# A change to a kernel

A Trainium2 kernel in raw Bass. Each change is traced through the code before it is run; then its result is given, and at the end why.

## The kernel

This version passes the check below. Lines that stand in the diff are not repeated here, as marked.

~~~python
from contextlib import ExitStack
import concourse.bass as bass
from concourse import mybir
F32 = mybir.dt.float32
F32R = mybir.dt.float32r
I32 = mybir.dt.int32
ALU = mybir.AluOpType
ACT = mybir.ActivationFunctionType
AX_X = mybir.AxisListType.X
P = 128
# ... lines 11 to 16 stand in the diff
    DFF = w1.shape[1]
    NK = D // P
    NJ = S // P
    NT = B * NJ
    NF = DFF // P
    TOP = S // 8
    SLOTS = B * TOP
    PER_EXPERT = VOCAB // E
    assert (NK, NJ, SLOTS) == (2, 2, P)
    x_tiles = x.rearrange("b (j p) d -> p (b j) d", p=P)
    out_tiles = out.rearrange("b (j p) d -> p (b j) d", p=P)
    wT_tiles = wT.rearrange("e (k p) r -> e p k r", p=P)
    w1_tiles = w1.rearrange("(k p) f -> p k f", p=P)
    w2_tiles = w2.rearrange("(f p) d -> p f d", p=P)
    with ExitStack() as ctx:
        def sb(name, shape, dt=F32):
            return ctx.enter_context(nc.sbuf_tensor(name, shape, dt))
        def psum(name, shape):
            return ctx.enter_context(nc.psum_tensor(name, shape, F32))
        def sem(name):
            return ctx.enter_context(nc.semaphore(name))
        x_in = sb("x_in", [P, NT, D])
        tok = sb("tok", [P, NT], I32)
        wT_in = sb("wT_in", [P, E, NK, D])
        w1_in = sb("w1_in", [P, NK, DFF])
        w2_in = sb("w2_in", [P, NF, D])
        wr_all = sb("wr_all", [P, D])
        br_all = sb("br_all", [P, 1])
# ... lines 45 to 51 stand in the diff
        minus_half = sb("minus_half", [P, NT])
        at_least = sb("at_least", [P, E + 1, NT])
        mask = sb("mask", [P, E, NT])
        w_hi = sb("w_hi", [P, E, NK, D], F32R)
        w_lo = sb("w_lo", [P, E, NK, D], F32R)
        stats = sb("stats", [P, NT, 6])
# ... lines 58 to 63 stand in the diff
        silu = sb("silu", [P, 2, NK, S])
        gu = sb("gu", [P, E, NK, S])
        gu_hi = sb("gu_hi", [P, E, NK, S], F32R)
        gu_lo = sb("gu_lo", [P, E, NK, S], F32R)
        x1 = sb("x1", [P, NT, D])
        stats2 = sb("stats2", [P, NJ, 6])
# ... lines 70 to 109 stand in the diff
        d_wr = sem("d_wr")
        d_b = sem("d_b")
        d_w1 = sem("d_w1")
        d_w2 = sem("d_w2")
        d_out = sem("d_out")
        s_iota = sem("s_iota")
        s_const = sem("s_const")
        s_half = sem("s_half")
        s_geq = sem("s_geq")
        s_mask = sem("s_mask")
        s_whi = sem("s_whi")
        s_wlo = [sem(f"s_wlo{e}") for e in range(E)]
        s_stats = sem("s_stats")
        s_mean = sem("s_mean")
        s_veps = sem("s_veps")
        s_rstd = sem("s_rstd")
        s_xn = sem("s_xn")
        s_xTps = sem("s_xTps")
        s_xhi = sem("s_xhi")
        s_xlo = sem("s_xlo")
        s_h = sem("s_h")
        s_silu = sem("s_silu")
        s_gu = sem("s_gu")
        s_ghi = sem("s_ghi")
        s_glo = sem("s_glo")
        s_y = sem("s_y")
        s_x1 = sem("s_x1")
        s_stats2 = sem("s_stats2")
        s_mean2 = sem("s_mean2")
        s_veps2 = sem("s_veps2")
        s_rstd2 = sem("s_rstd2")
        s_xn2 = sem("s_xn2")
        s_base = sem("s_base")
        s_logit = sem("s_logit")
# ... lines 144 to 152 stand in the diff
        s_gather = sem("s_gather")
# ... lines 154 to 162 stand in the diff
        s_g = sem("s_g")
        s_ffn = sem("s_ffn")
# ... lines 165 to 171 stand in the diff
        block = ctx.enter_context(nc.Block())
        @block.sync
        def _(sp):
            sp.dma_start(x_in[:, 0:NJ, :], x_tiles[:, 0:NJ, :]).then_inc(d_x[0], 16)
            sp.dma_start(wT_in[:, 1], wT_tiles[1]).then_inc(d_wT[1], 16)
            sp.dma_start(tok[:, :], tokens).then_inc(d_tok, 16)
            sp.dma_start(x_in[:, NJ:2 * NJ, :], x_tiles[:, NJ:2 * NJ, :]).then_inc(d_x[1], 16)
            sp.dma_start(wT_in[:, 3], wT_tiles[3]).then_inc(d_wT[3], 16)
            sp.dma_start(br_all[:, :], br.partition_broadcast(P)).then_inc(d_wr, 16)
            sp.dma_start(wr_all[:, :], wr.partition_broadcast(P)).then_inc(d_wr, 16)
            for b in range(2, B):
                sp.dma_start(x_in[:, NJ * b:NJ * b + NJ, :], x_tiles[:, NJ * b:NJ * b + NJ, :]).then_inc(d_x[b], 16)
            sp.dma_start(b1_cols[:, :], b1).then_inc(d_b, 16)
            sp.dma_start(b2_row[:, :], b2).then_inc(d_b, 16)
# ... lines 186 to 192 stand in the diff
        def _(pe):
            def transpose_xn(b):
                pe.wait_ge(s_xn, b + 1)
                wait(pe, s_xlo, b)
                for k in range(NK):
                    for j in range(NJ):
                        mm = pe.transpose(xT_ps[:, k, P * j:P * j + P], xn[:, j, P * k:P * k + P], ident[:, :])
                mm.then_inc(s_xTps, 1)
            def layer1(b, e):
                u = E * b + e
                pe.wait_ge(s_xlo, b + 1)
                if isinstance(b, int) and b == 0:
                    pe.wait_ge(s_wlo[e], 1)
                wait(pe, s_gu, u - 1)
                for f in range(NK):
                    rows = slice(P * f, P * f + P)
                    n = 0
                    for k in range(NK):
                        for w, v in ((w_hi, xT_hi), (w_hi, xT_lo), (w_lo, xT_hi)):
                            mm = pe.matmul(h_ps[e % 2][:, f, :], w[:, e, k, rows], v[:, b, k, :],
                                           start=(n == 0), stop=(n == 3 * NK - 1))
                            n += 1
                mm.then_inc(s_h, 1)
            def layer2(b, e):
                u = E * b + e
                pe.wait_ge(s_glo, u + 1)
                wait(pe, s_x1, NJ * (u - 1))
                for j in range(NJ):
                    cols = slice(P * j, P * j + P)
                    n = 0
                    for k in range(NK):
                        for g, w in ((gu_hi, w_hi), (gu_hi, w_lo), (gu_lo, w_hi)):
                            mm = pe.matmul(y_ps[e % 2][:, j, :], g[:, e, k, cols], w[:, e, k, :],
                                           start=(n == 0), stop=(n == 3 * NK - 1))
# ... lines 227 to 249 stand in the diff
                if not last:
                    transpose_xn(b + 1)
                layer1(b, 3)
                layer2(b, 1)
                if not last:
                    layer1(b + 1, 0)
                if not first:
                    logit_row(b - 1)
                layer2(b, 2)
# ... lines 259 to 266 stand in the diff
            layer1(0, 1)
            pe.wait_ge(s_const, 3)
            batch(0, first=True)
# ... lines 270 to 308 stand in the diff
            act.dma_start(wT_in[:, 2], wT_tiles[2]).then_inc(d_wT[2], 16)
            act.preload_act_table(ACT.Silu)
            def split_w(e):
                act.wait_ge(d_wT[e], 16)
                act.activation(w_hi[:, e], wT_in[:, e], ACT.Copy).then_inc(s_whi, 1)
# ... lines 314 to 372 stand in the diff
            pool.memset(minus_half[:, :], -0.5).then_inc(s_half, 1)
            def inverse_root(variance, shifted_var, target, shifted_signal, signal, count):
                pool.tensor_scalar(shifted_var, variance, EPS, None, ALU.add).then_inc(shifted_signal, 1)
                pool.wait_ge(shifted_signal, count)
                pool.tensor_tensor(target, shifted_var, minus_half[:, 0:target.shape[1]], ALU.pow).then_inc(signal, 1)
            def rstd_x(tiles, count):
                pool.wait_ge(s_mean, count)
                inverse_root(mean_var[:, tiles, 1], var_eps[:, tiles], rstd[:, tiles], s_veps, s_rstd, count)
            def rstd_x1(b):
                pool.wait_ge(s_mean2, b + 1)
                wait(pool, s_xn2, b)
                inverse_root(mean_var2[:, :, 1], var_eps2[:, :], rstd2[:, :], s_veps2, s_rstd2, b + 1)
            def split_w(e):
                pool.wait_ge(s_whi, e + 1)
                pool.tensor_tensor(w_lo[:, e], wT_in[:, e], w_hi[:, e].bitcast(F32), ALU.subtract).then_inc(s_wlo[e], 1)
            def low_part(b, e):
                u = E * b + e
                pool.wait_ge(s_ghi, u + 1)
                pool.tensor_tensor(gu_lo[:, e], gu[:, e], gu_hi[:, e].bitcast(F32),
# ... lines 392 to 398 stand in the diff
                    rstd_x1(b - 1)
                low_part(b, 2)
                low_part(b, 3)
                if not first:
                    add_base(b - 1)
                if not last:
                    low_part(b + 1, 0)
                    low_part(b + 1, 1)
            pool.wait_ge(s_half, 1)
            rstd_x(slice(0, NJ), 1)
# ... lines 409 to 415 stand in the diff
            for b in range(1, B - 1):
                batch(b)
            batch(B - 1, last=True)
            rstd_x1(B - 1)
            add_base(B - 1)
        @block.vector
        def _(dve):
            def statistics(source, st, mv, tiles, signal_st, count, signal):
                for j, t in enumerate(tiles):
                    dve.bn_stats(st[:, j, :], source[:, t, :]).then_inc(signal_st, 1)
                dve.wait_ge(signal_st, count)
                for j, t in enumerate(tiles):
                    aggr = dve.bn_aggr(mv[:, j, :], st[:, j, :])
                aggr.then_inc(signal, 1)
            def stats_x1(b):
                wait(dve, s_mean2, b)
                wait(dve, s_xn2, b)
                wait(dve, s_veps2, b)
# ... lines 434 to 441 stand in the diff
                                          ALU.subtract, ALU.mult)
# ... lines 443 to 462 stand in the diff
            def gate(b, e):
                u = E * b + e
                dve.wait_ge(s_silu, u + 1)
                wait(dve, s_glo, u - E + 1)
                dve.tensor_tensor(gu[:, e], silu[:, e % 2], h_ps[e % 2][:, :, :], ALU.mult).then_inc(s_gu, 1)
            def accumulate(b, e):
                u = E * b + e
                dve.wait_ge(s_y, u + 1)
                for j in range(NJ):
                    t = NJ * b + j
                    if e > 0:
                        dve.wait_ge(s_x1, NJ * (u - 1) + j + 1)
# ... lines 475 to 534 stand in the diff
            dve.tensor_scalar(ident[:, :], col_minus_row[:, 0:P], 0.0, None, ALU.is_equal).then_inc(s_const, 1)
            split_w(1)
            normalise_x(0)
            dve.memset(at_least[:, 0, :], 1.0).then_inc(s_geq, 1)
            dve.memset(at_least[:, E, :], 0.0).then_inc(s_geq, 1)
            dve.wait_ge(d_tok, 16)
            for e in range(1, E):
                dve.tensor_scalar(at_least[:, e, :], tok[:, :], float(e * PER_EXPERT), None,
                                  ALU.is_ge).then_inc(s_geq, 1)
            split_x(0)
            dve.wait_ge(s_geq, E + 1)
            dve.tensor_tensor(mask[:, :, :], at_least[:, 0:E, :], at_least[:, 1:E + 1, :],
                              ALU.subtract).then_inc(s_mask, 1)
            for b in range(1, B):
# ... lines 549 to 563 stand in the diff
            batch(B - 1, last=True)
# ... lines 565 to 601 stand in the diff
    from concourse.bass_utils import run_bass_kernel_spmd
    B, S, D = x.shape
    flat = np.ascontiguousarray
    arrays = {
        "x": flat(x),
        "tokens": flat(np.asarray(itok_BxS_13_99985).reshape(-1, P).T),
        "wT": flat(np.asarray(ctx_2048).transpose(0, 2, 1)),
        "wr": flat(np.asarray(L0_ffn_Wr).reshape(D)),
        "br": flat(L0_ffn_br),
        "w1": flat(L0_ffn_W1),
        "b1": flat(np.asarray(L0_ffn_b1).reshape(-1, P).T),
        "w2": flat(L0_ffn_W2),
        "b2": flat(np.asarray(L0_ffn_b2).reshape(1, D)),
    }
    nc = bacc.Bacc("TRN2", target_bir_lowering=False, num_devices=1)
    args = [nc.dram_tensor(f"in_{n}", a.shape, mybir.dt.from_np(a.dtype), kind="ExternalInput").ap()
            for n, a in arrays.items()]
    args.append(nc.dram_tensor("out", (B, S, D), F32, kind="ExternalOutput").ap())
    fused_layers(nc, *args)
    r = run_bass_kernel_spmd(nc, [{f"in_{n}": a for n, a in arrays.items()}], core_ids=[0])
    return r.results[0]["out"]
~~~

## The check

Each version is built for the chip and then run in the instruction-level simulator with its race detector on. The run must end, and the outputs must be finite and agree with the reference within bounds. A version can fail by a data race, a semaphore race, a deadlock, NaN or inf, wrong values, a read of memory that it has not written, or a refusal by the build. The simulator fills memory that was never written with NaN and refuses most reads of bytes that still belong to an earlier tile. The race detector takes semaphore waits and drains, with what follows from them, as order. Queue order serves between TensorE's matmuls and transposes, except in the row-tile case below; on another engine it does not order a compute instruction's write after an earlier compute instruction's read, whatever the distance. It also counts as data races, when nothing orders them, two engines on one PSUM bank and 32-partition quadrant, reads included; two matmuls from different row tiles of one tiling mode into one bank and quadrant; and two Pool instructions in which different Q7 cores both read or both write the same 16 partitions, the cores being counted from each operand's start partition. A wait on an engine's compute instruction covers its earlier compute instructions. Most reads of SBUF or PSUM bytes last written under another tensor's name are refused, padding included.

## Change 1, to the kernel above

~~~diff
--- before.py
+++ after.py
@@ -11,6 +11,8 @@
 VOCAB = 12500
 EPS = 1e-5
 NOT_CHOSEN = 1000.0
+WARM_START = 30
+WARM_RANK = 14
 def fused_layers(nc, x, tokens, wT, wr, br, w1, b1, w2, b2, out):
     B, S, D = x.shape
     E = wT.shape[0]
@@ -45,7 +47,10 @@
         b1_cols = sb("b1_cols", [P, NF])
         b2_row = sb("b2_row", [1, D])
         col_minus_row = sb("col_minus_row", [P, S], I32)
-        slot_of_batch = sb("slot_of_batch", [P, B, SLOTS], I32)
+        slot_iota = sb("slot_iota", [P, B, SLOTS], I32)
+        slot_of_batch = sb("slot_of_batch", [P, B, SLOTS])
+        same_batch = sb("same_batch", [P, SLOTS])
+        warm = sb("warm", [P, 2 * S], mybir.dt.bfloat16)
         ident = sb("ident", [P, P])
         earlier = sb("earlier", [P, NJ, S])
         ones = sb("ones", [P, P])
@@ -58,6 +63,7 @@
         mean_var = sb("mean_var", [P, NT, 2])
         var_eps = sb("var_eps", [P, NT])
         rstd = sb("rstd", [P, NT])
+        minus_mean = sb("minus_mean", [P, NT])
         xn = sb("xn", [P, NJ, D])
         xT_hi = sb("xT_hi", [P, B, NK, S], F32R)
         xT_lo = sb("xT_lo", [P, B, NK, S], F32R)
@@ -70,40 +76,38 @@
         mean_var2 = sb("mean_var2", [P, NJ, 2])
         var_eps2 = sb("var_eps2", [P, NJ])
         rstd2 = sb("rstd2", [P, NJ])
-        xn2 = sb("xn2", [P, NJ, D])
+        xn2 = sb("xn2", [P, NT, D])
         base = sb("base", [P, NT, D])
         product = sb("product", [P, NJ, D])
         logits = sb("logits", [P, NT])
         diag = sb("diag", [P, NJ, P])
-        above = sb("above", [P, NJ])
-        tied = sb("tied", [P, NJ])
+        above = sb("above", [P, NT])
+        tied = sb("tied", [P, NT])
         scratch_above = sb("scratch_above", [P, NJ, S])
         scratch_tied = sb("scratch_tied", [P, NJ, S])
-        rank = sb("rank", [P, NT])
-        slot_rank = sb("slot_rank", [P, NJ])
-        select = sb("select", [P, NJ, SLOTS])
+        select = sb("select", [P, NT, SLOTS])
         selectT = sb("selectT", [P, NT, P], F32R)
         top_logit = sb("top_logit", [P, B])
         shifted = sb("shifted", [P, NT])
-        expo = sb("expo", [P, NT])
-        expo_top = sb("expo_top", [P, NT])
-        expo_sum = sb("expo_sum", [P, B])
-        expo_inv = sb("expo_inv", [P, B])
-        weight = sb("weight", [P, NT])
+        expo = sb("expo", [P, 1])
+        expo_inv = sb("expo_inv", [P, 1])
+        weight = sb("weight", [P, 1])
         fxT = sb("fxT", [P, NK, SLOTS])
         gT = sb("gT", [P, NF, SLOTS])
-        ffn = sb("ffn", [P, D])
         ffn_hi = sb("ffn_hi", [P, D], F32R)
         ffn_lo = sb("ffn_lo", [P, D], F32R)
         result = sb("result", [P, NT, D])
         h_ps = [psum(f"h_ps{i}", [P, NK, S]) for i in range(2)]
         y_ps = [psum(f"y_ps{i}", [P, NJ, D]) for i in range(2)]
         xT_ps = psum("xT_ps", [P, NK, S])
-        logit_ps = psum("logit_ps", [P, S])
-        fxT_ps = psum("fxT_ps", [P, 2 * NK, SLOTS])
+        logit_ps = psum("logit_ps", [P, 2 * S])
+        fx_ps = psum("fx_ps", [P, 2 * S])
+        fxT_ps = fx_ps[:, 0:NK * SLOTS].rearrange("p (k s) -> p k s", k=NK)
+        shift_ps = fx_ps[:, NK * SLOTS:NK * SLOTS + 1]
         selT_ps = psum("selT_ps", [P, 4, P])
-        ffn_ps = logit_ps
-        sum_ps = xT_ps[:, 0, 0:NT]
+        ffn_ps = logit_ps[:, 0:D]
+        sum_ps = logit_ps[:, D:D + 1]
+        out_ps = [h_ps[0], h_ps[1], y_ps[0], y_ps[1]]
         d_x = [sem(f"d_x{b}") for b in range(B)]
         d_tok = sem("d_tok")
         d_wT = [sem(f"d_wT{e}") for e in range(E)]
@@ -144,9 +148,7 @@
         s_diag = sem("s_diag")
         s_lrow = sem("s_lrow")
         s_count = sem("s_count")
-        s_rank = sem("s_rank")
         s_top = sem("s_top")
-        s_srank = sem("s_srank")
         s_select = sem("s_select")
         s_selT = sem("s_selT")
         s_selTsb = sem("s_selTsb")
@@ -154,9 +156,7 @@
         s_fx = sem("s_fx")
         s_shift = sem("s_shift")
         s_exp = sem("s_exp")
-        s_etop = sem("s_etop")
         s_sum = sem("s_sum")
-        s_esum = sem("s_esum")
         s_einv = sem("s_einv")
         s_weight = sem("s_weight")
         s_hid = sem("s_hid")
@@ -165,7 +165,15 @@
         s_fhi = sem("s_fhi")
         s_flo = sem("s_flo")
         s_add = sem("s_add")
+        s_warm = sem("s_warm")
+        s_slots = sem("s_slots")
+        s_same = sem("s_same")
+        s_same0 = sem("s_same0")
+        s_mmean = sem("s_mmean")
+        s_gathered = sem("s_gathered")
+        s_shifted = sem("s_shifted")
         s_res = sem("s_res")
+        s_res_act = sem("s_res_act")
         def wait(eng, semaphore, value):
             if not isinstance(value, int) or value > 0:
                 eng.wait_ge(semaphore, value)
@@ -186,7 +194,7 @@
             sp.dma_start(w1_in[:, :, :], w1_tiles).then_inc(d_w1, 16)
             sp.dma_start(w2_in[:, :, :], w2_tiles).then_inc(d_w2, 16)
             for b in range(B):
-                sp.wait_ge(s_res, NJ * b + NJ)
+                sp.wait_ge((s_res, s_res_act)[b % 2], b // 2 + 1)
                 sp.dma_start(out_tiles[:, NJ * b:NJ * b + NJ, :], result[:, NJ * b:NJ * b + NJ, :]).then_inc(d_out, 16)
             sp.wait_ge(d_out, 16 * B)
         @block.tensor
@@ -227,23 +235,38 @@
                             n += 1
                 mm.then_inc(s_y, 1)
             def logit_row(b):
-                pe.wait_ge(s_diag, b + 1)
+                pe.wait_ge(s_diag, NJ * (b + 1))
                 wait(pe, s_top, b)
                 for j in range(NJ):
                     mm = pe.matmul(logit_ps[:, P * j:P * j + P], ones[:, :], diag[:, j, :], start=True, stop=True)
                 mm.then_inc(s_lrow, 1)
             def gather(b):
                 pe.wait_ge(s_select, b + 1)
-                wait(pe, s_selTsb, b)
-                for j in range(NJ):
-                    mm = pe.transpose(selT_ps[:, j, :], select[:, j, :], ident[:, :])
-                mm.then_inc(s_selT, 1)
                 for k in range(NK):
                     for j in range(NJ):
-                        first = isinstance(b, int) and b == 0 and (k, j) == (0, 0)
-                        mm = pe.matmul(fxT_ps[:, k, :], xn2[:, j, P * k:P * k + P], select[:, j, :],
-                                       start=first, stop=False, skip_group_check=True)
+                        t = NJ * b + j
+                        mm = pe.matmul(fxT_ps[:, k, :], xn2[:, t, P * k:P * k + P], select[:, t, :],
+                                       start=(b == 0 and k == 0 and j == 0), stop=False, skip_group_check=True)
                 mm.then_inc(s_gather, 1)
+                pe.wait_ge(s_shift, b + 1)
+                for j in range(NJ):
+                    t = NJ * b + j
+                    mm = pe.matmul(shift_ps, select[:, t, :], shifted[:, t:t + 1], start=False, stop=False,
+                                   skip_group_check=True)
+                mm.then_inc(s_shifted, 1)
+            def transpose_select(b):
+                wait(pe, s_selTsb, b)
+                for j in range(NJ):
+                    mm = pe.transpose(selT_ps[:, j, :], select[:, NJ * b + j, :], ident[:, :])
+                mm.then_inc(s_selT, 1)
+            def put_base(b):
+                pe.wait_ge(s_base, b + 1)
+                for j in range(NJ):
+                    pe.matmul(out_ps[b][:, j, :], ident[:, :], base[:, NJ * b + j, :], start=(j == 0), stop=False,
+                              skip_group_check=True)
+            def keep_warm(n):
+                for _ in range(n):
+                    pe.matmul(xT_ps[:, :, :], warm[:, 0:P], warm[:, :], start=True, stop=True)
             def batch(b, first=False, last=False):
                 layer1(b, 2)
                 layer2(b, 0)
@@ -259,8 +282,8 @@
                 if not last:
                     layer1(b + 1, 1)
                 layer2(b, 3)
-                if not first:
-                    gather(b - 1)
+            pe.wait_ge(s_warm, 1)
+            keep_warm(WARM_START)
             pe.wait_ge(s_const, 1)
             transpose_xn(0)
             layer1(0, 0)
@@ -270,39 +293,57 @@
             for b in range(1, B - 1):
                 batch(b)
             batch(B - 1, last=True)
+            for b in range(B - 1):
+                gather(b)
+                transpose_select(b)
+            pe.wait_ge(s_x1, NJ * E * B)
+            for b in range(B - 1):
+                put_base(b)
             logit_row(B - 1)
+            put_base(B - 1)
+            keep_warm(WARM_RANK)
             gather(B - 1)
-            hid = [t[:, i, :] for t in (h_ps[0], h_ps[1], y_ps[0], y_ps[1]) for i in range(1)]
+            transpose_select(B - 1)
+            hid = (xT_ps[:, 0, 0:SLOTS], selT_ps[:, 0, :], fx_ps[:, 0:SLOTS])
             pe.wait_ge(s_fx, 1)
             pe.wait_ge(d_w1, 16)
             pe.wait_ge(d_w2, 16)
             pe.wait_ge(d_b, 32)
-            pe.wait_ge(s_top, B)
-            pe.matmul(ffn_ps[:, :], ones[0:1, :], b2_row[:, :], start=True, stop=False)
+            def ffn_in(f):
+                for k in range(NK):
+                    mm = pe.matmul(hid[f % 3], w1_in[:, k, P * f:P * f + P], fxT[:, k, :],
+                                   start=(k == 0), stop=(k == NK - 1))
+                mm.then_inc(s_hid, 1)
             def ffn_out(f):
                 pe.wait_ge(s_g, f + 1)
-                return pe.matmul(ffn_ps[:, :], gT[:, f, :], w2_in[:, f, :], start=False, stop=(f == NF - 1))
-            for f in range(NF):
-                wait(pe, s_g, f - 3)
-                for k in range(NK):
-                    mm = pe.matmul(hid[f % 4][:, 0:SLOTS], w1_in[:, k, P * f:P * f + P], fxT[:, k, :],
-                                   start=(k == 0), stop=(k == NK - 1))
-                mm.then_inc(s_hid, 1)
-                if f >= 2:
-                    ffn_out(f - 2)
-            ffn_out(NF - 2)
-            ffn_out(NF - 1).then_inc(s_ffn, 1)
-            pe.wait_ge(s_etop, 1)
-            pe.matmul(sum_ps, ones[:, :], expo_top[:, :], start=True, stop=True).then_inc(s_sum, 1)
+                return pe.matmul(ffn_ps, gT[:, f, :], w2_in[:, f, :], start=False, stop=(f == NF - 1))
+            ffn_in(0)
+            pe.wait_ge(s_exp, 1)
+            pe.wait_ge(s_same, 1)
+            pe.wait_ge(s_top, B)
+            pe.matmul(sum_ps, same_batch[:, :], expo[:, :], start=True, stop=True).then_inc(s_sum, 1)
             pe.wait_ge(s_selTsb, B)
+            ffn_in(1)
+            ffn_in(2)
+            pe.wait_ge(s_einv, 1)
+            pe.matmul(ffn_ps, ones[0:1, :], b2_row[:, :], start=True, stop=False)
+            for f in range(3, NF):
+                ffn_out(f - 3)
+                ffn_in(f)
+            for f in range(NF - 3, NF):
+                mm = ffn_out(f)
+            mm.then_inc(s_ffn, 1)
             pe.wait_ge(s_fhi, 1)
-            for t in range(NT):
-                bank = (h_ps[0], h_ps[1], y_ps[0], y_ps[1])[t // 2]
-                pe.matmul(bank[:, t % 2, :], selectT[:, t, :], ffn_hi[:, :], start=True, stop=False)
-                pe.wait_ge(s_flo, 1)
-                mm = pe.matmul(bank[:, t % 2, :], selectT[:, t, :], ffn_lo[:, :], start=False, stop=True)
-                if t % 2:
-                    mm.then_inc(s_add, 1)
+            for b in range(B):
+                for j in range(NJ):
+                    pe.matmul(out_ps[b][:, j, :], selectT[:, NJ * b + j, :], ffn_hi[:, :], start=False, stop=False,
+                              skip_group_check=True)
+                if b == 0:
+                    pe.wait_ge(s_flo, 1)
+                for j in range(NJ):
+                    mm = pe.matmul(out_ps[b][:, j, :], selectT[:, NJ * b + j, :], ffn_lo[:, :], start=False, stop=True,
+                                   skip_group_check=True)
+                mm.then_inc(s_add, 1)
         @block.scalar
         def _(act):
             act.dma_start(wT_in[:, 0], wT_tiles[0]).then_inc(d_wT[0], 16)
@@ -314,59 +355,81 @@
             def split_x(b):
                 act.wait_ge(s_xTps, b + 1)
                 act.activation(xT_hi[:, b], xT_ps[:, :, :], ACT.Copy).then_inc(s_xhi, 1)
-            def unit(b, e):
+            def normalise_x(b):
+                act.wait_ge(s_mmean, 1)
+                act.wait_ge(s_xTps, b)
+                for j in range(NJ):
+                    t = NJ * b + j
+                    n = act.activation(xn[:, j, :], x_in[:, t, :], ACT.Identity, bias=minus_mean[:, t:t + 1],
+                                       scale=rstd[:, t:t + 1])
+                n.then_inc(s_xn, 1)
+            def gate(b, e):
                 u = E * b + e
                 act.wait_ge(s_h, u + 1)
                 wait(act, s_gu, u - 1)
                 act.activation(silu[:, e % 2], h_ps[e % 2][:, :, :], ACT.Silu).then_inc(s_silu, 1)
-                act.wait_ge(s_gu, u + 1)
+            def high_part(b, e):
+                act.wait_ge(s_gu, E * b + e + 1)
                 act.activation(gu_hi[:, e], gu[:, e], ACT.Copy).then_inc(s_ghi, 1)
             def diagonal(b):
-                act.wait_ge(s_logit, b + 1)
                 wait(act, s_lrow, b)
                 for j in range(NJ):
                     t = NJ * b + j
-                    d = act.activation(diag[:, j, :], ident[:, :], ACT.Copy, scale=logits[:, t:t + 1])
-                d.then_inc(s_diag, 1)
+                    act.wait_ge(s_logit, t + 1)
+                    act.activation(diag[:, j, :], ident[:, :], ACT.Copy, scale=logits[:, t:t + 1]).then_inc(s_diag, 1)
             def keep_selectT(b):
                 act.wait_ge(s_selT, b + 1)
                 act.activation(selectT[:, NJ * b:NJ * b + NJ, :], selT_ps[:, 0:NJ, :], ACT.Copy).then_inc(s_selTsb, 1)
             def batch(b, first=False, last=False):
-                unit(b, 2)
+                gate(b, 2)
+                high_part(b, 2)
                 if not last:
                     split_x(b + 1)
-                unit(b, 3)
+                gate(b, 3)
                 if not first:
                     diagonal(b - 1)
-                if not last:
-                    unit(b + 1, 0)
-                    unit(b + 1, 1)
-                if not first:
-                    keep_selectT(b - 1)
+                high_part(b, 3)
+                if not last:
+                    gate(b + 1, 0)
+                    high_part(b + 1, 0)
+                    gate(b + 1, 1)
+                    high_part(b + 1, 1)
             split_w(0)
             split_w(1)
             split_x(0)
             split_w(2)
             split_w(3)
-            unit(0, 0)
-            unit(0, 1)
+            gate(0, 0)
+            normalise_x(1)
+            high_part(0, 0)
+            gate(0, 1)
+            high_part(0, 1)
             batch(0, first=True)
+            normalise_x(2)
             for b in range(1, B - 1):
                 batch(b)
+                if b < B - 2:
+                    normalise_x(b + 2)
             batch(B - 1, last=True)
             act.preload_act_table(ACT.Exp)
+            for b in range(B - 1):
+                keep_selectT(b)
             diagonal(B - 1)
-            act.wait_ge(s_shift, 1)
-            act.activation(expo[:, :], shifted[:, :], ACT.Exp).then_inc(s_exp, 1)
+            act.wait_ge(s_shifted, B)
+            act.activation(expo[:, :], shift_ps, ACT.Exp).then_inc(s_exp, 1)
             act.preload_act_table(ACT.Gelu)
             keep_selectT(B - 1)
-            hid = [t[:, 0, :] for t in (h_ps[0], h_ps[1], y_ps[0], y_ps[1])]
+            hid = (xT_ps[:, 0, 0:SLOTS], selT_ps[:, 0, :], fx_ps[:, 0:SLOTS])
             act.wait_ge(d_b, 32)
             for f in range(NF):
                 act.wait_ge(s_hid, f + 1)
-                act.activation(gT[:, f, :], hid[f % 4][:, 0:SLOTS], ACT.Gelu, bias=b1_cols[:, f:f + 1]).then_inc(s_g, 1)
+                act.activation(gT[:, f, :], hid[f % 3], ACT.Gelu, bias=b1_cols[:, f:f + 1]).then_inc(s_g, 1)
             act.wait_ge(s_ffn, 1)
-            act.activation(ffn_hi[:, :], ffn_ps[:, :], ACT.Copy).then_inc(s_fhi, 1)
+            act.wait_ge(s_weight, 1)
+            act.activation(ffn_hi[:, :], ffn_ps, ACT.Copy, scale=weight[:, 0:1]).then_inc(s_fhi, 1)
+            for b in range(1, B, 2):
+                act.wait_ge(s_add, b + 1)
+                act.activation(result[:, NJ * b:NJ * b + NJ, :], out_ps[b][:, :, :], ACT.Copy).then_inc(s_res_act, 1)
         @block.gpsimd
         def _(pool):
             pool.iota(col_minus_row[:, :], [[1, S]], base=0, channel_multiplier=-1).then_inc(s_iota, 1)
@@ -392,7 +455,8 @@
                                    ALU.subtract).then_inc(s_glo, 1)
             def add_base(b):
                 pool.wait_ge(s_xn2, b + 1)
-                pool.tensor_tensor(base[:, NJ * b:NJ * b + NJ, :], x1[:, NJ * b:NJ * b + NJ, :], xn2[:, :, :],
+                pool.tensor_tensor(base[:, NJ * b:NJ * b + NJ, :], x1[:, NJ * b:NJ * b + NJ, :],
+                                   xn2[:, NJ * b:NJ * b + NJ, :],
                                    ALU.add).then_inc(s_base, 1)
             def batch(b, first=False, last=False):
                 if not first:
@@ -409,7 +473,7 @@
             split_w(0)
             split_w(2)
             rstd_x(slice(NJ, NT), 2)
-            pool.iota(slot_of_batch[:, :, :], [[-TOP, B], [1, SLOTS]], base=0, channel_multiplier=0).then_inc(s_iota, 1)
+            pool.iota(slot_iota[:, :, :], [[-TOP, B], [1, SLOTS]], base=0, channel_multiplier=0).then_inc(s_iota, 1)
             low_part(0, 0)
             low_part(0, 1)
             batch(0, first=True)
@@ -434,8 +498,7 @@
                 dve.wait_ge(s_x1, NJ * E * (b + 1))
                 statistics(x1, stats2, mean_var2, [NJ * b + j for j in range(NJ)], s_stats2, NJ * b + NJ, s_mean2)
             def normalise_x(b):
-                dve.wait_ge(s_rstd, 1 if isinstance(b, int) and b == 0 else 2)
-                wait(dve, s_xTps, b)
+                dve.wait_ge(s_rstd, 1)
                 for j in range(NJ):
                     t = NJ * b + j
                     n = dve.tensor_scalar(xn[:, j, :], x_in[:, t, :], mean_var[:, t, 0:1], rstd[:, t:t + 1],
@@ -443,20 +506,18 @@
                 n.then_inc(s_xn, 1)
             def normalise_x1(b):
                 dve.wait_ge(s_rstd2, b + 1)
-                wait(dve, s_gather, b)
-                wait(dve, s_base, b)
-                for j in range(NJ):
-                    n = dve.tensor_scalar(xn2[:, j, :], x1[:, NJ * b + j, :], mean_var2[:, j, 0:1], rstd2[:, j:j + 1],
+                for j in range(NJ):
+                    t = NJ * b + j
+                    n = dve.tensor_scalar(xn2[:, t, :], x1[:, t, :], mean_var2[:, j, 0:1], rstd2[:, j:j + 1],
                                           ALU.subtract, ALU.mult)
                 n.then_inc(s_xn2, 1)
             def router(b):
                 dve.wait_ge(s_xn2, b + 1)
-                wait(dve, s_logit, b)
-                for j in range(NJ):
-                    t = NJ * b + j
-                    r = dve.tensor_tensor_reduce(product[:, j, :], xn2[:, j, :], wr_all[:, :], 1.0, br_all[:, 0:1],
-                                                 ALU.mult, ALU.add, logits[:, t:t + 1])
-                r.then_inc(s_logit, 1)
+                wait(dve, s_logit, NJ * b)
+                for j in range(NJ):
+                    t = NJ * b + j
+                    dve.tensor_tensor_reduce(product[:, j, :], xn2[:, t, :], wr_all[:, :], 1.0, br_all[:, 0:1],
+                                             ALU.mult, ALU.add, logits[:, t:t + 1]).then_inc(s_logit, 1)
             def split_x(b):
                 dve.wait_ge(s_xhi, b + 1)
                 dve.tensor_tensor(xT_lo[:, b], xT_ps[:, :, :], xT_hi[:, b].bitcast(F32), ALU.subtract).then_inc(s_xlo, 1)
@@ -475,60 +536,53 @@
                     dve.scalar_tensor_tensor(out=x1[:, t, :], in0=y_ps[e % 2][:, j, :], scalar=mask[:, e, t:t + 1],
                                              in1=(x_in if e == 0 else x1)[:, t, :], op0=ALU.mult,
                                              op1=ALU.add).then_inc(s_x1, 1)
-            def ranks(b):
+            def choose(b):
                 dve.wait_ge(s_lrow, b + 1)
-                wait(dve, s_rank, b)
-                for j in range(NJ):
-                    t = NJ * b + j
-                    dve.tensor_scalar(scratch_above[:, j, :], logit_ps[:, :], logits[:, t:t + 1], 0.0, ALU.is_gt,
-                                      ALU.add, accum_out=above[:, j:j + 1]).then_inc(s_count, 1)
-                    dve.scalar_tensor_tensor(out=scratch_tied[:, j, :], in0=logit_ps[:, :], scalar=logits[:, t:t + 1],
-                                             in1=earlier[:, j, :], op0=ALU.is_equal, op1=ALU.mult,
-                                             accum_out=tied[:, j:j + 1]).then_inc(s_count, 1)
-                dve.reduce_max(top_logit[:, b:b + 1], logit_ps[:, :], AX_X).then_inc(s_top, 1)
+                wait(dve, s_count, 2 * NJ * b)
+                for j in range(NJ):
+                    t = NJ * b + j
+                    n = P * (j + 1)
+                    dve.tensor_scalar(scratch_above[:, j, :], logit_ps[:, 0:S], logits[:, t:t + 1], 0.0, ALU.is_gt,
+                                      ALU.add, accum_out=above[:, t:t + 1]).then_inc(s_count, 1)
+                    dve.scalar_tensor_tensor(out=scratch_tied[:, j, 0:n], in0=logit_ps[:, 0:n],
+                                             scalar=logits[:, t:t + 1], in1=earlier[:, j, 0:n], op0=ALU.is_equal,
+                                             op1=ALU.mult, accum_out=tied[:, t:t + 1]).then_inc(s_count, 1)
                 dve.wait_ge(s_count, 2 * NJ * (b + 1))
-                dve.tensor_tensor(rank[:, NJ * b:NJ * b + NJ], above[:, :], tied[:, :], ALU.add).then_inc(s_rank, 1)
-            def choose(b):
-                dve.wait_ge(s_rank, b + 1)
-                wait(dve, s_gather, b)
-                wait(dve, s_select, b)
-                for j in range(NJ):
-                    t = NJ * b + j
-                    dve.tensor_scalar(slot_rank[:, j:j + 1], rank[:, t:t + 1], float(TOP), NOT_CHOSEN, ALU.is_ge,
-                                      ALU.mult).then_inc(s_srank, 1)
-                dve.wait_ge(s_srank, NJ * (b + 1))
-                for j in range(NJ):
-                    t = NJ * b + j
-                    s = dve.tensor_scalar(select[:, j, :], slot_of_batch[:, b, :], slot_rank[:, j:j + 1],
-                                          rank[:, t:t + 1], ALU.subtract, ALU.is_equal)
+                for j in range(NJ):
+                    t = NJ * b + j
+                    s = dve.tensor_scalar(select[:, t, :], slot_of_batch[:, b, :], above[:, t:t + 1],
+                                          tied[:, t:t + 1], ALU.subtract, ALU.is_equal)
                 s.then_inc(s_select, 1)
+                dve.reduce_max(top_logit[:, b:b + 1], logit_ps[:, 0:S], AX_X).then_inc(s_top, 1)
+                dve.wait_ge(s_top, b + 1)
+                dve.tensor_scalar(shifted[:, NJ * b:NJ * b + NJ], logits[:, NJ * b:NJ * b + NJ],
+                                  top_logit[:, b:b + 1], None, ALU.subtract).then_inc(s_shift, 1)
             def split_w(e):
                 dve.wait_ge(s_whi, e + 1)
                 dve.tensor_tensor(w_lo[:, e], wT_in[:, e], w_hi[:, e].bitcast(F32), ALU.subtract).then_inc(s_wlo[e], 1)
             def batch(b, first=False, last=False):
                 if not first:
                     stats_x1(b - 1)
-                if not last:
-                    normalise_x(b + 1)
                 gate(b, 2)
-                accumulate(b, 0)
                 if not first:
                     normalise_x1(b - 1)
                     router(b - 1)
+                accumulate(b, 0)
                 if not last:
                     split_x(b + 1)
                 gate(b, 3)
                 accumulate(b, 1)
                 if not last:
                     gate(b + 1, 0)
-                accumulate(b, 2)
-                if not first:
-                    ranks(b - 1)
-                if not last:
-                    gate(b + 1, 1)
+                    accumulate(b, 2)
                 if not first:
                     choose(b - 1)
+                if last:
+                    accumulate(b, 2)
+                if not last:
+                    gate(b + 1, 1)
                 accumulate(b, 3)
+            dve.memset(warm[:, :], 0.0).then_inc(s_warm, 1)
             dve.wait_ge(d_x[0], 16)
             statistics(x_in, stats, mean_var, range(NJ), s_stats, NJ, s_mean)
             dve.wait_ge(s_iota, 1)
@@ -549,15 +603,29 @@
                 dve.wait_ge(d_x[b], 16)
             statistics(x_in, stats[:, NJ:NT, :], mean_var[:, NJ:NT, :], range(NJ, NT), s_stats, NT, s_mean)
             split_w(3)
+            dve.wait_ge(s_rstd, 2)
+            dve.scalar_tensor_tensor(out=minus_mean[:, NJ:NT], in0=mean_var[:, NJ:NT, 0], scalar=-1.0,
+                                     in1=rstd[:, NJ:NT], op0=ALU.mult, op1=ALU.mult).then_inc(s_mmean, 1)
             gate(0, 0)
             dve.memset(ones[:, :], 1.0).then_inc(s_const, 1)
+            dve.memset(same_batch[:, :], 0.0).then_inc(s_same0, 1)
+            dve.wait_ge(s_same0, 1)
+            for b in range(B):
+                m = dve.memset(same_batch[TOP * b:TOP * b + TOP, TOP * b:TOP * b + TOP], 1.0)
+            m.then_inc(s_same, 1)
+            dve.wait_ge(s_iota, 2)
+            dve.tensor_scalar(slot_of_batch[:, :, :], slot_iota[:, :, :], float(TOP), NOT_CHOSEN, ALU.is_ge,
+                              ALU.mult).then_inc(s_slots, 1)
+            dve.wait_ge(s_slots, 1)
+            dve.tensor_tensor(slot_of_batch[:, :, :], slot_of_batch[:, :, :], slot_iota[:, :, :],
+                              ALU.add).then_inc(s_slots, 1)
             dve.tensor_scalar(earlier[:, 0, :], col_minus_row[:, :], 0.0, None, ALU.is_lt).then_inc(s_const, 1)
             dve.tensor_scalar(earlier[:, 1, :], col_minus_row[:, :], float(P), None, ALU.is_lt).then_inc(s_const, 1)
             gate(0, 1)
             dve.wait_ge(s_mask, 1)
             batch(0, first=True)
             dve.wait_ge(d_wr, 32)
-            dve.wait_ge(s_iota, 2)
+            dve.wait_ge(s_slots, 2)
             dve.wait_ge(s_const, 4)
             for b in range(1, B - 1):
                 batch(b)
@@ -565,37 +633,21 @@
             stats_x1(B - 1)
             normalise_x1(B - 1)
             router(B - 1)
-            ranks(B - 1)
             choose(B - 1)
-            dve.wait_ge(s_top, B)
-            for b in range(B):
-                v = dve.tensor_scalar(shifted[:, NJ * b:NJ * b + NJ], logits[:, NJ * b:NJ * b + NJ],
-                                      top_logit[:, b:b + 1], None, ALU.subtract)
-            v.then_inc(s_shift, 1)
             dve.wait_ge(s_gather, B)
-            dve.tensor_copy(fxT[:, :, :], fxT_ps[:, 0:NK, :]).then_inc(s_fx, 1)
-            dve.wait_ge(s_exp, 1)
-            dve.scalar_tensor_tensor(out=expo_top[:, :], in0=rank[:, :], scalar=float(TOP), in1=expo[:, :],
-                                     op0=ALU.is_lt, op1=ALU.mult).then_inc(s_etop, 1)
-            dve.wait_ge(s_ffn, 1)
+            dve.wait_ge(s_shifted, B)
+            dve.tensor_copy(fxT[:, :, :], fxT_ps).then_inc(s_fx, 1)
+            dve.wait_ge(s_sum, 1)
+            dve.reciprocal(expo_inv[:, :], sum_ps).then_inc(s_einv, 1)
+            dve.wait_ge(s_einv, 1)
+            dve.tensor_tensor(weight[:, :], expo[:, :], expo_inv[:, :], ALU.mult).then_inc(s_weight, 1)
+            dve.wait_ge(s_weight, 1)
             dve.wait_ge(s_fhi, 1)
-            dve.tensor_tensor(ffn_lo[:, :], ffn_ps[:, :], ffn_hi[:, :].bitcast(F32), ALU.subtract).then_inc(s_flo, 1)
-            dve.wait_ge(s_sum, 1)
-            dve.reduce_sum(expo_sum[:, :], sum_ps.rearrange("p (b j) -> p b j", j=NJ), AX_X).then_inc(s_esum, 1)
-            dve.wait_ge(s_esum, 1)
-            dve.reciprocal(expo_inv[:, :], expo_sum[:, :]).then_inc(s_einv, 1)
-            dve.wait_ge(s_einv, 1)
-            for b in range(B):
-                v = dve.tensor_scalar(weight[:, NJ * b:NJ * b + NJ], expo_top[:, NJ * b:NJ * b + NJ],
-                                      expo_inv[:, b:b + 1], None, ALU.mult)
-            v.then_inc(s_weight, 1)
-            dve.wait_ge(s_weight, 1)
-            dve.wait_ge(s_base, B)
-            for t in range(NT):
-                bank = (h_ps[0], h_ps[1], y_ps[0], y_ps[1])[t // 2]
-                dve.wait_ge(s_add, t // 2 + 1)
-                dve.scalar_tensor_tensor(out=result[:, t, :], in0=bank[:, t % 2, :], scalar=weight[:, t:t + 1],
-                                         in1=base[:, t, :], op0=ALU.mult, op1=ALU.add).then_inc(s_res, 1)
+            dve.scalar_tensor_tensor(out=ffn_lo[:, :], in0=ffn_ps, scalar=weight[:, 0:1],
+                                     in1=ffn_hi[:, :].bitcast(F32), op0=ALU.mult, op1=ALU.subtract).then_inc(s_flo, 1)
+            for b in range(0, B, 2):
+                dve.wait_ge(s_add, b + 1)
+                dve.tensor_copy(result[:, NJ * b:NJ * b + NJ, :], out_ps[b][:, :, :]).then_inc(s_res, 1)
 def kernel(x, itok_BxS_13_99985, ctx_2048, L0_ffn_Wr, L0_ffn_br, L0_ffn_W1, L0_ffn_b1, L0_ffn_W2, L0_ffn_b2):
     import numpy as np
     import concourse.bacc as bacc
~~~

### Trace

1. Hunks in order.
- Constants `WARM_START`, `WARM_RANK`.
- SBUF: new `slot_iota`, `same_batch`, `warm`, `minus_mean`; `xn2`, `select`, `above`, `tied` widened to NT; `expo`, `weight` become [P,1].
- PSUM: `logit_ps` and `fx_ps` are [P,512]; `fxT_ps` and `shift_ps` lie in `fx_ps`; `ffn_ps` and `sum_ps` lie in `logit_ps`; `out_ps` is `h_ps`/`y_ps`.
- Semaphores added and removed; SP waits on `s_res`/`s_res_act`.
- PE: `gather` moved to the tail, `transpose_select`, `put_base`, `keep_warm`, FFN on three `hid` banks.
- ACT: `normalise_x`, `gate`/`high_part`, Exp from `shift_ps`, copies of odd batches.
- Pool: `add_base` slice, iota target.
- DVE: `choose` merged with `ranks`, batch order, constants, new tail.

2. Sizes. `TOP*B == 128`, NJ=2 and NK=2 give S=256, TOP=32, B=4, NT=8, D=256. E=4 from `layer1(b, 3)`. PSUM: `h_ps`×2, `y_ps`×2, `xT_ps`, `logit_ps`, `fx_ps`, `selT_ps`, each 512 fp32, so 8 banks of 2 KiB. The SBUF total cannot be formed because DFF is not printed; growth is about 6+3+2+1+0.5 KiB, less 1 KiB for `ffn`.

3. `xn` now has two writers. DVE writes it for b=0, ACT for b=1..3. ACT waits `s_xTps >= b`, so the transposes of b-1 have read it. For b=1, `s_xTps >= 1` follows PE's `s_xn >= 1`, which follows DVE's write. The increments of `s_xn` are therefore chained 1, 2, 3, 4. `s_mmean` follows `s_rstd >= 2`, which follows `s_mean >= 2` and `d_x[1..3]`. `minus_mean[:, 2:8]` is written, and t=2..7 are the columns read.

4. Does ACT's order deadlock? `normalise_x(2)` comes after `batch(0)` and needs `s_xTps >= 2`, given in PE `batch(0)` after `s_xn >= 2`. PE `batch(1)` runs `layer1(1,2)` and `layer2(1,0)`, then `transpose_xn(2)`, needing `s_xn >= 3`. ACT `batch(0)` ends with `high_part(1,1)`, needing `s_gu >= 6`; DVE `gate(1,1)` needs `layer1(1,1)`, issued in PE `batch(0)`. No cycle. `normalise_x(3)` after `batch(1)` repeats this. In the last batch DVE `choose(2)` needs `s_lrow >= 3`; PE issues `logit_row(2)` after `layer2(3,1)`, whose wait `s_x1 >= 24` is already met.

5. `diagonal(b-1)` sits between `gate(b,3)` and `high_part(b,3)`. It needs `s_logit >= t+1` from `router(b-1)`, which follows DVE `gate(b,2)` and `s_rstd2 >= b`. Pool's `rstd_x1(b-1)` precedes `low_part(b,2)` and needs only `stats_x1(b-1)`. Counts: two increments of `s_logit` and `s_diag` per batch, matching `NJ * b` and `NJ * (b + 1)`.

6. Removed waits in `normalise_x1`. `s_gather` and `s_base` guarded the reuse of `xn2`, which now has one slice per tile. `mean_var2` and `rstd2` keep `s_xn2` waits in `stats_x1` and `rstd_x1`.

7. `choose(b)`. The scratch tiles are rewritten after `wait(dve, s_count, 4b)`. Does `s_count` cover the accumulator outputs `above` and `tied`? The increment sits on the producing instruction, and the read follows `s_count >= 4(b+1)`. The trimmed `0:n` drops only columns where `earlier` is zero: for j=0, column minus row < 0 needs column < 128. `slot_of_batch` holds s−32b, plus 1000 where that is ≥ 32, so s−32b−above == tied picks rank < 32 only. `s_slots >= 2` precedes the first `choose`. `logit_row(b)` waits `s_top >= b`, attached to `reduce_max`, the last PSUM reader.

8. `warm`. The memset is followed by `s_warm`, waited by PE. Output is 512 columns of one bank. The first `keep_warm` precedes `transpose_xn(0)` in TensorE order. The second writes `xT_ps`, last read by DVE `split_x(3)`; PE waited `s_xlo >= 4` in `layer1(3,e)`, and `s_xlo` follows `s_xhi`.

9. The `fx_ps` bank. The single `start=True` clears the bits of the whole bank on all quadrants; the Trainium skill, page "PSUM — Partial Sum Buffer", states that a later matmul without the flag overwrites where bits are clear. So k=1 and `shift_ps` (column 256) begin by overwriting, and no other start reaches this bank until `ffn_in(2)`. The readers: `act.wait_ge(s_shifted, B)` then Exp reads `shift_ps`; `dve.wait_ge(s_gather, B)` and `dve.wait_ge(s_shifted, B)` then `tensor_copy` reads `fxT_ps`, columns 0:256. Both span 128 partitions of the same bank.

10. Does anything order those two reads? Before the Exp, ACT has waited on `s_logit >= 8`, `s_lrow`, `s_selT >= 3`, `s_shifted >= 4`. `s_shifted >= 4` follows `s_select >= 4` and `s_shift >= 4`, DVE instructions of `choose(3)`, all before the copy. ACT never waits on `s_fx` there. Before the copy, DVE has no wait on `s_exp`; its newest knowledge of ACT comes through PE up to `gather(3)`, that is `s_diag >= 8` and `s_selTsb`, both before the Exp. The same page states that two engines on one bank and quadrant collide, read against read included, even at disjoint columns, and the check counts this. Both reads are released by the same increment with no edge between them: an unordered pair on every schedule.

11. Earlier tail accesses. `transpose_select(b)` waits `s_selTsb >= b`; ACT's `keep_selectT(0..2)` follow its `batch(3)`, which needs nothing from the tail. `put_base` writes `y_ps` after `s_x1 >= 32`, and `h_ps` after `s_glo >= 16` in `layer2(3,3)`, which follows DVE `gate(3,3)`. `start=(j == 0)` clears the bank once and j=1 overwrites. `put_base(3)` needs `s_base >= 4`, which needs only `s_xn2 >= 4`.

12. Later accesses. `ffn_in(1)` writes `selT_ps` after `s_selTsb >= 4`; `ffn_in(2)` writes `fx_ps` after `s_fx` and `s_exp`. `ffn_in(f)` follows `ffn_out(f-3)`, waiting `s_g >= f-2`. The `b2_row` matmul waits `s_einv`, after the read of `sum_ps`. ACT's read of `ffn_ps` precedes DVE's by `s_fhi`. Final copies: batch b is read after `s_add >= b+1`, each in its own bank; SP waits 1, 1, 2, 2 on the alternating semaphores.

13. Operands. `same_batch` memsets start at partitions 0, 32, 64, 96, after `s_same0`. fp32 matmuls with a one-column output are new; the Trainium skill does not say that they are refused. No DVE instruction takes two PSUM tensor inputs, and Pool touches no PSUM.

14. Weighing. No cycle, semaphore miscount or unwritten read turned up, and no printed line shows a build refusal. The one fault that follows from the printed lines is step 10: ACT's Exp on `shift_ps` and DVE's copy of `fxT_ps` share the `fx_ps` bank with no order. The forecast is a data race of the PSUM bank-conflict kind, met in the tail.

Verdict before the run: it fails with a data race (chance of passing: 7 in 100).

### Result

The version failed with a data race.

~~~text
PsumBankConflict: PSUM bank conflict (core 0): Activation READ(fx_ps) and the earlier DVE READ(fx_ps) both use PSUM bank 6, partitions 0-31, and nothing orders them: the earlier instruction is DVE instruction #164 and engine Activation is only synchronized with DVE instructions through #163.
Prior Instruction I-1263 : DVE TensorCopy wait:S[s_shifted]>=4 out=[dt.float32@fxT_set:[[256, 128], [1, 256]]] in=[dt.float32@fx_ps_set:[[512, 128], [1, 256]]]  update:S[s_fx]++1
Current Instruction I-864 : ACT Activation wait:S[s_shifted]>=4 out=[dt.float32@expo_set:[[1, 128], [1, 1]]] in=[dt.float32@fx_ps_set+256:[[512, 128], [1, 1]], 0, 1, 0] func=ActivationFunctionType.Exp  update:S[s_exp]++1
~~~

## Trying a fix

Step 10 found this pair. DVE #164 is the `tensor_copy` of `fxT_ps`; Activation's Exp on column 256 shares bank 6 and knows DVE only through #163. Both wait `s_shifted` >= 4. Exp must follow `s_fx`, which releases the FFN input first.

~~~diff
--- before.py
+++ after.py
@@ -417,4 +417,5 @@
             diagonal(B - 1)
             act.wait_ge(s_shifted, B)
+            act.wait_ge(s_fx, 1)
             act.activation(expo[:, :], shift_ps, ACT.Exp).then_inc(s_exp, 1)
             act.preload_act_table(ACT.Gelu)
~~~

The wait for `s_fx` >= 1 puts Exp after the DVE copy, so the bank is read by one engine at a time. The copy needs only `s_gather` and `s_shifted`, both reached without Exp or `keep_selectT(B - 1)`, so no cycle arises. PE still waits on `s_exp` before `ffn_in(2)` rewrites the bank. The remaining risk is a later fault in the tail that this message hid; the printed waits there appear complete. Chance of passing: 88 in 100.

The patched version passed the check.

The run confirms that one added wait orders the two reads; the patched version was not run on a chip. It cures the fault and gives up only their overlap. "Exp must follow `s_fx`" is too strong: `dve.wait_ge(s_exp, 1)` before the copy would order the same pair, since Exp does not need the copy, but the FFN input would then wait for Exp. That order was not run.

## Why change 1 failed

Two engines that access one PSUM bank and quadrant need an order between them. The Trainium skill, page "PSUM — Partial Sum Buffer", includes reads against reads and disjoint columns. It says that colliding readers raise `PSUM_COLLISION` and mostly get wrong data, so on a chip overlapping reads could do both (not run). Before the change Exp read `shifted` from SBUF, so only VectorE read that bank.

The trace in hindsight. Steps 9 and 10 decided it and named the exact pair.

Step 2 inferred E=4 from `layer1(b, 3)`, since the input shapes are not printed; the 512-column `fx_ps` and the final `s_shifted` count in the message agree with S=256 and B=4. The doubt of step 13 is settled for the build and simulator only: the patched version keeps the one-column matmul into `shift_ps`.

To carry over. When a change packs a small matmul output into spare columns of a PSUM tensor, list every engine that reads or writes that bank, and for each pair of accesses by different engines to one quadrant of it find the chain of waits or drains that orders them; two readers released by the same TensorE increment are not ordered with each other by that increment.
